# A change to a kernel

A Trainium2 kernel in raw Bass. Each change is traced through the code before it is run; then its result is given, and at the end why.

## The inputs

From the reference program:

~~~python
kernel_name = 'mk_conv_preact_d1_conv_nchw256_4d78be'
~~~

The reference program's inputs, by name, type and shape:

~~~text
x: float32 [4, 256, 64, 64]
L0_conv_ln1_w: float32 [256]
L0_conv_ln1_b: float32 [256]
L0_conv_ln2_w: float32 [256]
L0_conv_ln2_b: float32 [256]
L0_conv_qkv1_w: float32 [768, 256]
L0_conv_proj1_w: float32 [256, 256]
L0_conv_proj1_b: float32 [256]
L0_conv_qkv2_w: float32 [768, 256]
L0_conv_proj2_w: float32 [256, 256]
L0_conv_proj2_b: float32 [256]
L0_conv_qkv3_w: float32 [768, 256]
L0_conv_proj3_w: float32 [256, 256]
L0_conv_proj3_b: float32 [256]
L0_conv_tc_conv_w: float32 [256, 256]
L0_conv_tc_conv_b: float32 [256]
L0_conv_tc_bn1_g: float32 [256]
L0_conv_tc_bn1_b: float32 [256]
L0_conv_tc_pool_w: float32 [256, 256]
L0_conv_tc_bn2_g: float32 [256]
L0_conv_tc_bn2_b: float32 [256]
L0_conv_tc_trans_w: float32 [256, 1280]
L0_conv_tc_trans_b: float32 [256]
L0_conv_tc_bn3_g: float32 [256]
L0_conv_tc_bn3_b: float32 [256]
L0_conv_mlp_c1_w: float32 [1024, 256]
L0_conv_mlp_c1_b: float32 [1024]
L0_conv_mlp_bn1_g: float32 [1024]
L0_conv_mlp_bn1_b: float32 [1024]
L0_conv_mlp_dw_w: float32 [1024, 1, 3, 3]
L0_conv_mlp_dw_b: float32 [1024]
L0_conv_mlp_bn2_g: float32 [1024]
L0_conv_mlp_bn2_b: float32 [1024]
L0_conv_mlp_c2_w: float32 [256, 1024]
L0_conv_mlp_c2_b: float32 [256]
L0_conv_mlp_bn3_g: float32 [256]
L0_conv_mlp_bn3_b: float32 [256]
~~~

## The kernel

This version passes the check below. Parts that the changes do not touch are left out, as marked.

~~~python
from contextlib import ExitStack
import concourse.bass as bass
# ... lines 3 to 8 stand in the diff
B, C, H, W = 4, 256, 64, 64
HID = 4 * C
P = 128
CT = C // P
HT = HID // P
PX = H * W
CH_ROWS = 8
CHUNK = CH_ROWS * W
NCH = H // CH_ROWS
HEADS, HD = 8, C // 8
PAIRS = HEADS // 2
QB, KB = 8, 10
NQ, NK = QB * QB, KB * KB
HALO = 3
EPS = 1e-5
START = 1
# ... lines 25 to 31 stand in the diff
        n = len(range(px, W, r))
        starts = list(range(0, n - QB + 1, QB))
        if starts[-1] + QB < n:
            starts.append(n - QB)
# ... lines 36 to 40 left out
def runs_of(r):
    starts = [c0 for c0, _ in blocks_of(r)]
    out, i = [], 0
    while i < len(starts):
        n, d = 1, QB * r
        while i + n < len(starts) and starts[i + n] - starts[i + n - 1] == d:
            n += 1
        out.append((i, n, starts[i], d))
        i += n
    return out
BLOCKS = {r: blocks_of(r) for r in (1, 2, 3)}
NBMAX = 9
KBANK = 512 // NK
STRIP_BASE = {1: 0, 2: 8, 3: 16}
BLOCK_BASE = {1: 0, 2: 8 * len(BLOCKS[1]), 3: 8 * len(BLOCKS[1]) + 8 * len(BLOCKS[2])}
STRIPS_PER_B = 25
BLOCKS_PER_B = BLOCK_BASE[3] + 9 * len(BLOCKS[3])
TAIL_STRIPS = NCH + 1
VECS = ["ln1_w", "ln1_b", "ln2_w", "ln2_b", "proj1_b", "proj2_b", "proj3_b", "tc_conv_b", "tc_bn1_g", "tc_bn1_b",
# ... lines 60 to 67 left out
CONST_COLS = _at
def build(nc, x, wqkv, wproj, wtrans, wconv, wpool, wc1, wc2, wdw, vecs, hvecs, consts, out):
    with ExitStack() as ctx:
        def sb(name, shape, dt=F32):
            return ctx.enter_context(nc.sbuf_tensor(name, shape, dt))
# ... lines 73 to 79 stand in the diff
        tsum_w = sb("tsum_w", [P, CT, C])
        c1_w = sb("c1_w", [P, CT, HID])
        c2_w = sb("c2_w", [P, HT, C])
        dw_w = sb("dw_w", [P, HT, 9])
        vec = sb("vec", [P, len(VECS), CT])
        hvec = sb("hvec", [P, len(HVECS), HT])
        V = {n: vec[:, i, :] for i, n in enumerate(VECS)}
# ... lines 87 to 90 left out
        identb = sb("identb", [P, P], BF16)
        pair_b = sb("pair_b", [NQ, P], BF16)
        mask_b = sb("mask_b", [NQ, 4 * NK], BF16)
# ... lines 94 to 112 stand in the diff
        sq = work[:, 0:2 * CHUNK].rearrange("p (a n) -> p a n", a=2)
        std = work[:, 1024:1536]
# ... lines 115 to 121 stand in the diff
        gt = [gflat[:, o + i * CHUNK:o + (i + 1) * CHUNK] for i in range(2)]; o += 2 * CHUNK
        cv = [gflat[:, o + i * CHUNK:o + (i + 1) * CHUNK] for i in range(2)]; o += 2 * CHUNK
# ... lines 124 to 135 stand in the diff
        s1, s2, s3, f3 = sm(0), sm(2), sm(4), sm(6)
        b1c, bias0, fb, tb3 = sm(8), sm(10), sm(12), sm(14)
        hb, hs1, hs2 = sm(16, HT), sm(24, HT), sm(32, HT)
        eps = sm(40, 1)
        ps = sb("ps", [P, 24])
# ... lines 141 to 159 stand in the diff
        cen2_ready, sq2_done, var2_ready, std2_done, rs2_done, n2_done = (sem(n) for n in ("cen2_ready", "sq2_done", "var2_ready", "std2_done", "rs2_done", "n2_done"))
        xv = x.rearrange("b (t p) h w -> b p t (h w)", p=P)
        x4 = x.rearrange("b (t p) h w -> b p t h w", p=P)
# ... lines 163 to 175 stand in the diff
                sp.wait_ge(fin_done, (b * TAIL_STRIPS + s) * CT + START)
                row = s * CH_ROWS - 1 + k0
                for t in range(CT):
                    sp.dma_start(xr[:, t, k0:k1, :], x4[b, :, t, bass.ds(row, k1 - k0), :]).then_inc(xr_in, 16)
                sp.wait_ge(fin_done, (b * TAIL_STRIPS + s + 1) * CT + START)
# ... lines 181 to 186 stand in the diff
                sp.wait_ge(out_sent, b * (TAIL_STRIPS * CT * 16) + START)
                sp.dma_start(pool_w, wpool).then_inc(pw_in, 16)
                sp.dma_start(t4_w, wtrans[:, 8:10, :]).then_inc(pw_in, 16)
                sp.wait_ge(acc_added, (b + 1) * STRIPS_PER_B * CT + START)
                residual(b, 0, 1, CH_ROWS)
                with sp.Fori(1, NCH) as s:
                    residual(b, s, 0, CH_ROWS)
                residual(b, NCH, 0, 1)
# ... lines 195 to 203 stand in the diff
            nc.gpsimd.memset(n1p[:], 0.0).then_inc(pads_zero, 1)
            pool.wait_ge(pads_zero, 3)
            def settle():
                pool.sem_inc(pool_passed, 1)
            def affine1(b, m, s):
                n = (b * NCH + s) * HT + m
                pool.wait_ge(gelu1_done, n + 1 + START)
                settle()
                nc.gpsimd.tensor_scalar(hs[:, m, 2:KB, 1:W + 1], gt[m % 2].rearrange("p (r w) -> p r w", r=CH_ROWS),
                                        hs1[:, m:m + 1], HV["mlp_bn1_b"][:, m:m + 1], ALU.mult, ALU.add).then_inc(h_done, 1)
            def shift(b, m, s):
# ... lines 215 to 217 left out
                nc.gpsimd.tensor_copy(hs[:, m, 0:2, 1:W + 1], hs[:, m, CH_ROWS:KB, 1:W + 1]).then_inc(shift_done, 1)
            def strip(b, s):
                for m in range(HT):
                    if isinstance(s, int):
                        pass
                    else:
                        pool.wait_ge(shift_done, (b * NCH + s) * HT + START)
                    affine1(b, m, s)
                    if m >= 1:
                        shift(b, m - 1, s)
                shift(b, HT - 1, s)
            with pool.Fori(0, B) as b:
# ... lines 230 to 237 stand in the diff
                pool.wait_ge(shift_done, (b + 1) * NCH * HT + START)
                settle()
# ... lines 240 to 246 stand in the diff
            mm = nc.tensor.matmul
            pe.wait_ge(w_in, 10 * 16)
            for i in range(3):
# ... lines 250 to 290 left out
            def front(b, c):
# ... lines 292 to 297 left out
                last.then_inc(cen_ready, 1)
                pe.wait_ge(xc_done, n + START)
# ... lines 300 to 302 left out
                last.then_inc(conv_ready, 1)
                pe.wait_ge(sq_done, n + 1 + START)
                pe.wait_ge(std_done, n + START)
                for k in range(CT):
                    last = mm(bank[2][:, :], meanm, sq[:, k, :], start=(k == 0), stop=(k == CT - 1))
                last.then_inc(var_ready, 1)
                pe.wait_ge(acc_init, n + START)
                for t in range(CT):
                    for k in range(CT):
                        mm(bank[5 + t][:, :], tsum_w[:, k, t * P:(t + 1) * P], gc[k], start=(k == 0), stop=False)
                pe.wait_ge(xc_done, n + 1 + START)
                for t in range(CT):
# ... lines 315 to 395 stand in the diff
                    if 0 <= i - 2 < nb:
                        weigh(i - 2)
                    if 0 <= i - 3 < nb:
# ... lines 399 to 408 stand in the diff
                n = b * NCH + s
                f = b * TAIL_STRIPS + s
                tc = [acc[:, k, bass.ds(s * CH_ROWS, CH_ROWS), :] for k in range(CT)] if fresh else None
# ... lines 412 to 424 left out
                def up(m):
                    q = n * HT + m
                    if m >= 2:
                        pe.wait_ge(gelu1_done, q - 1 + START)
# ... lines 429 to 448 left out
            with pe.Fori(0, B) as b:
                gn_and_pool(b)
                with pe.Fori(0, NCH) as c:
# ... lines 452 to 460 stand in the diff
                    tail(b, s, 0, CH_ROWS, True)
# ... lines 462 to 468 stand in the diff
            v = nc.vector
            dve.wait_ge(w_in, 10 * 16)
            nchain = [0]
            def link(ins):
                nchain[0] += 1
                ins.then_inc(gn_chain, 1)
                dve.wait_ge(gn_chain, nchain[0])
# ... lines 476 to 484 left out
            v.tensor_copy(left_b[:].rearrange("p j n -> p (j n)"), cc("left")[0:96, :])
            for i in range(2):
                v.tensor_copy(right_b[:, i, :], cc("right")[0:96, :])
# ... lines 488 to 493 stand in the diff
            link(v.tensor_scalar(hs2, HV["mlp_bn2_g"], BN_SCALE, None, ALU.mult))
            link(v.tensor_tensor(b1c, s1, V["tc_conv_b"], ALU.mult))
            link(v.tensor_tensor(b1c, b1c, V["tc_bn1_b"], ALU.add))
# ... lines 497 to 508 left out
            v.tensor_scalar(dw_w[:, :, 4:5], dw_w[:, :, 4:5], 1.0, None, ALU.add).then_inc(setup_v, 2)
            dve.wait_ge(setup_v, 3)
# ... lines 511 to 513 left out
            def group_norm(b):
                cnt = [0]
                def step(ins):
# ... lines 517 to 535 left out
                dve.wait_ge(gstd_done, b + 1 + START)
# ... lines 537 to 542 left out
                v.tensor_tensor(pg, pin, gr, ALU.mult).then_inc(g_ready, 1)
                dve.wait_ge(pool_ready, b + 1 + START)
                step(v.tensor_tensor(pv_, bank[7][:, 8:10], s2, ALU.mult))
                step(v.tensor_tensor(pv_, pv_, V["tc_bn2_b"], ALU.add))
                v.tensor_scalar(pv_, pv_, 0.0, None, ALU.max).then_inc(pool_done, 1)
                dve.wait_ge(tbias_ready, b + 1 + START)
                step(v.tensor_tensor(tb3, bank[7][:, 16:18], bias0, ALU.add))
                step(v.tensor_tensor(tb3, tb3, s3, ALU.mult))
                v.tensor_tensor(tb3, tb3, V["tc_bn3_b"], ALU.add).then_inc(tb3_done, 1)
                return cnt[0]
            GN_STEPS = 13
            def front(b, c):
                n = b * NCH + c
# ... lines 556 to 562 stand in the diff
                dve.wait_ge(init_ready, n + 1 + START)
# ... lines 564 to 594 stand in the diff
                        dve.wait_ge(mt_ready, bc0 + i - 1 + START)
                    v.tensor_reduce(mx[:, i % 2, :], bank[i % 2][:, 0:4 * NK].rearrange("p (j n) -> p j n", j=PAIRS), AX_X, ALU.max).then_inc(max_done, 1)
                def copy_max(i):
# ... lines 598 to 604 stand in the diff
                    v.reciprocal(rec[:, i % 2, :], o_[:, :, 64]).then_inc(rec_done, 1)
                    dve.wait_ge(rec_done, bc0 + i + 1 + START)
                    if i >= 2:
                        dve.wait_ge(at_ready, bc0 + i - 1 + START)
# ... lines 609 to 612 left out
                    last.then_inc(norm_done, 1)
                def copy_out(i):
                    c0, skip = BLOCKS[r][i]
                    dve.wait_ge(at_ready, bc0 + i + 1 + START)
                    if i == 0:
                        dve.wait_ge(comp_ready, sc * CT + START)
                    c0, skip = BLOCKS[r][i]
                    a = c0 + skip * r
# ... lines 621 to 628 stand in the diff
                        copy_max(i - 1)
                    if 0 <= i - 2 < nb:
# ... lines 631 to 641 stand in the diff
                if fresh:
                    dve.wait_ge(std2_done, n + 1 + START)
                    v.reciprocal(rstd, std).then_inc(rs2_done, 1)
# ... lines 645 to 649 left out
                for m in range(HT):
                    q = f * HT + m
                    if fresh:
                        dve.wait_ge(h_done, n * HT + m + 1 + START)
                    elif m == 0:
                        dve.wait_ge(hs_zero, b * 2 + 2 + START)
# ... lines 656 to 660 left out
                    for k in range(9):
                        win = hs[:, m, k0 + k // 3:k1 + k // 3, k % 3:k % 3 + W]
                        if k == 0:
                            v.tensor_scalar(cvm, win, dw_w[:, m, 0:1], HV["mlp_dw_b"][:, m:m + 1], ALU.mult, ALU.add).then_inc(tap_done, 1)
                        else:
                            dve.wait_ge(tap_done, q * 9 + k + START)
                            v.scalar_tensor_tensor(cvm, win, dw_w[:, m, k:k + 1], cvm, ALU.mult, ALU.add).then_inc(tap_done, 1)
                dve.wait_ge(c2_ready, (f + 1) * HT + START)
                for t in range(CT):
                    o_ = obv[:, t, k0:k1, :]
                    dve.wait_ge(out_sent, f * CT * 16 + START)
                    v.scalar_tensor_tensor(o_, bank[5 + t][:, k0 * W:k1 * W].rearrange("p (r w) -> p r w", r=k1 - k0), f3[:, t:t + 1],
                                           acc[:, t, bass.ds(s * CH_ROWS - 1 + k0, k1 - k0), :], ALU.mult, ALU.add).then_inc(res_done, 1)
                dve.wait_ge(xr_in, (f + 1) * CT * 16)
                for t in range(CT):
                    o_ = obv[:, t, k0:k1, :]
                    dve.wait_ge(res_done, f * CT + t + 1 + START)
                    v.scalar_tensor_tensor(o_, o_, fb[:, t:t + 1], xr[:, t, k0:k1, :], ALU.add, ALU.add).then_inc(fin_done, 1)
            with dve.Fori(0, B) as b:
# ... lines 680 to 705 stand in the diff
            act.wait_ge(setup_v, 3)
            def group_std(b):
                act.wait_ge(gn_chain, b * 13 + GN_BASE + 6)
                fn(gsd, gt2, ACT.Sqrt).then_inc(gstd_done, 1)
            def front(b, c):
                n = b * NCH + c
                act.wait_ge(cen_ready, n + 1 + START)
                act.wait_ge(var_ready, n + START)
                for t in range(CT):
                    last = fn(sq[:, t, :], bank[t][:, :], ACT.Square)
                last.then_inc(sq_done, 1)
                act.wait_ge(conv_ready, n + 1 + START)
                act.wait_ge(init_ready, n + START)
                for t in range(CT):
                    last = fn(xc[:, t, :], bank[3 + t][:, :], ACT.Relu, bias=b1c[:, t:t + 1], scale=s1[:, t:t + 1])
                last.then_inc(xc_done, 1)
                act.wait_ge(var_ready, n + 1 + START)
# ... lines 723 to 765 stand in the diff
                if fresh:
                    if isinstance(s, int):
                        act.wait_ge(acc_added, (b + 1) * STRIPS_PER_B * CT + START)
                        act.wait_ge(tb3_done, b + 1 + START)
# ... lines 770 to 780 left out
                    fn(std, bank[2][:, :], ACT.Sqrt, bias=eps).then_inc(std2_done, 1)
                def gelu1(m):
# ... lines 783 to 786 left out
                    else:
                        act.wait_ge(h_done, n * HT + START)
                    if isinstance(s, int) and m == 0:
                        act.wait_ge(hs_zero, b * 2 + 1 + START)
                    fn(gt[m % 2], bank[3 + m % 2][:, :], ACT.Gelu, bias=hb[:, m:m + 1]).then_inc(gelu1_done, 1)
                def gelu2(m):
# ... lines 793 to 796 left out
                    fn(h2[m % 2][:, k0 * W:k1 * W], cv[m % 2][:, k0 * W:k1 * W], ACT.Gelu).then_inc(gelu2_done, 1)
# ... lines 798 to 803 left out
            GN_BASE = SETUP_LINKS
            with act.Fori(0, B) as b:
# ... lines 806 to 819 stand in the diff
    def put(name, a):
        c[:a.shape[0], CO[name][0]:CO[name][0] + a.shape[1]] = a
# ... lines 822 to 877 left out
~~~

## The check

Each version is built for the chip and then run in the instruction-level simulator with its race detector on. The run must end, and the outputs must be finite and agree with the reference within bounds. A version can fail by a data race, a semaphore race, a deadlock, NaN or inf, wrong values, a read of memory that it has not written, or a refusal by the build. The simulator fills memory that was never written with NaN and refuses most reads of bytes that still belong to an earlier tile. The race detector takes semaphore waits and drains, with what follows from them, as order. Queue order serves between TensorE's matmuls and transposes, except in the row-tile case below; on another engine it does not order a compute instruction's write after an earlier compute instruction's read, whatever the distance. It also counts as data races, when nothing orders them, two engines on one PSUM bank and 32-partition quadrant, reads included; two matmuls from different row tiles of one tiling mode into one bank and quadrant; and two Pool instructions in which different Q7 cores both read or both write the same 16 partitions, the cores being counted from each operand's start partition. A wait on an engine's compute instruction covers its earlier compute instructions. Most reads of SBUF or PSUM bytes last written under another tensor's name are refused, padding included.

## Change 1, to the kernel above

~~~diff
--- before.py
+++ after.py
@@ -3,6 +3,7 @@
 from concourse import mybir
 F32 = mybir.dt.float32
 BF16 = mybir.dt.bfloat16
+F16 = mybir.dt.float16
 ALU = mybir.AluOpType
 ACT = mybir.ActivationFunctionType
 AX_X = mybir.AxisListType.X
@@ -25,7 +26,8 @@
 BN_SCALE = (1.0 + EPS) ** -0.5
 ROWS3 = 3 * 3 * QB
 N1H, N1W = ROWS3 + 2 * HALO, W + 2 * HALO
-STRIPS = {1: 8, 2: 8, 3: 9}
+LOOPS = {1: ((2 * QB, 0), (2 * QB, QB), 3), 2: ((2 * QB, 0), (2 * QB, 1), 3), 3: ((3 * QB, 0), (3 * QB, 1), 2)}
+REST = {1: (6 * QB, 7 * QB), 2: (6 * QB, 6 * QB + 1), 3: (6 * QB, 6 * QB + 1, 2, 3 * QB + 2, 6 * QB + 2)}
 def blocks_of(r):
     out = []
     for px in range(r):
@@ -73,7 +75,7 @@
         def sem(name):
             return ctx.enter_context(nc.semaphore(name))
         bank = [ctx.enter_context(nc.psum_tensor(f"bank{i}", [P, 512], F32)) for i in range(8)]
-        qkv_w = sb("qkv_w", [P, 3, CT, 3 * C])
+        qkv_w = sb("qkv_w", [P, 2, 3, CT, 3 * C], F16)
         comp_w = sb("comp_w", [P, 3, 2, C])
         conv_w = sb("conv_w", [P, CT, C])
         t0_w = sb("t0_w", [P, CT, C])
@@ -94,19 +96,25 @@
         left_b = sb("left_b", [96, 4, NK], BF16)
         right_b = sb("right_b", [96, 2, P], BF16)
         g = sb("g", [P, CT, PX])
-        n1p = sb("n1p", [P, CT, N1H, N1W])
+        n1p = sb("n1p", [P, 2, CT, N1H, N1W], F16)
         acc = sb("acc", [P, CT, ROWS3, W])
-        KW = NBMAX * NK
-        work = sb("work", [P, 2 * KW + 2 * KW + 2 * CHUNK + 3 * PAIRS * 65 + 2 * 512])
-        o = 0
-        nbk = work[:, o:o + 2 * KW].rearrange("p (k i n) -> p k i n", k=CT, i=NBMAX); o += 2 * KW
-        ks = work[:, o:o + 2 * KW].rearrange("p (k i n) -> p k i n", k=CT, i=NBMAX); o += 2 * KW
-        attn = work[:, o:o + 2 * CHUNK].rearrange("p (a r w) -> p a r w", a=2, r=CH_ROWS); o += 2 * CHUNK
-        vb = [work[0:NK, o + i * PAIRS * 65:o + (i + 1) * PAIRS * 65].rearrange("p (j c) -> p j c", j=PAIRS)
-              for i in range(3)]
-        o += 3 * PAIRS * 65
-        pb = [work[0:NK, o + i * 512:o + (i + 1) * 512] for i in range(2)]
-        qd = sb("qd", [P, CT, NBMAX, 4, NQ])
+        KW = 2 * CT * NBMAX * NK // 2
+        QW = 2 * CT * NBMAX * 4 * NQ // 2
+        VW = PAIRS * 65
+        gflat = g[:].rearrange("p a n -> p (a n)")
+        work = sb("work", [P, 3 * KW + 2 * CHUNK + VW])
+        def blocks16(a):
+            return a.bitcast(F16).rearrange("p (s k i n) -> p s k i n", s=2, k=CT, i=NBMAX)
+        qd0 = sb("qd0", [P, QW])
+        nbk = [blocks16(work[:, 0:KW]), blocks16(work[:, KW:2 * KW])]
+        ks = [blocks16(work[:, 2 * KW:3 * KW]), blocks16(gflat[:, QW:QW + KW])]
+        qd = [a.bitcast(F16).rearrange("p (s t i h q) -> p s t i h q", s=2, t=CT, i=NBMAX, h=4) for a in (qd0[:], gflat[:, 0:QW])]
+        attn = work[:, 3 * KW:3 * KW + 2 * CHUNK].rearrange("p (a r w) -> p a r w", a=2, r=CH_ROWS)
+        o = QW + KW
+        pb = [gflat[0:NK, o + i * 512:o + (i + 1) * 512] for i in range(2)]
+        o += 2 * 512
+        vb = [a.rearrange("p (j c) -> p j c", j=PAIRS) for a in (
+            gflat[0:NK, o:o + VW], gflat[0:NK, o + VW:o + 2 * VW], work[0:NK, 3 * KW + 2 * CHUNK:3 * KW + 2 * CHUNK + VW])]
         mx = sb("mx", [P, 2, PAIRS], BF16)
         rec = sb("rec", [P, 2, PAIRS])
         an = sb("an", [P, 2, PAIRS, HD])
@@ -115,7 +123,6 @@
         rstd = work[:, 1536:2048]
         nt = work[:, 2048:3072].rearrange("p (a n) -> p a n", a=2)
         xc = work[:, 3072:4096].rearrange("p (a n) -> p a n", a=2)
-        gflat = g[:].rearrange("p a n -> p (a n)")
         HSW = W + 2
         hs = gflat[:, 0:HT * KB * HSW].rearrange("p (m r w) -> p m r w", m=HT, r=KB)
         o = HT * KB * HSW
@@ -124,12 +131,14 @@
         h2 = [sq[:, i, :] for i in range(2)]
         xr = work[:, 3072:4096].rearrange("p (t r w) -> p t r w", t=CT, r=CH_ROWS)
         obv = work[:, 4096:5120].rearrange("p (t r w) -> p t r w", t=CT, r=CH_ROWS)
-        pr_w = n1p[:].rearrange("p a r w -> p (a r w)")[:, 0:3 * CT * C].rearrange("p (i k c) -> p i k c", i=3, k=CT)
-        tr_w = n1p[:].rearrange("p a r w -> p (a r w)")[:, 1536:1536 + 10 * C].rearrange("p (k c) -> p k c", k=10)
-        cst = n1p[:].rearrange("p a r w -> p (a r w)")[:, 4096:4096 + CONST_COLS]
+        stage = n1p[:].rearrange("p s a r w -> p (s a r w)").bitcast(F32)
+        qkv32 = gflat[:, 0:3 * CT * 3 * C].rearrange("p (i k c) -> p i k c", i=3, k=CT)
+        pr_w = stage[:, 0:3 * CT * C].rearrange("p (i k c) -> p i k c", i=3, k=CT)
+        tr_w = stage[:, 1536:1536 + 10 * C].rearrange("p (k c) -> p k c", k=10)
+        cst = stage[:, 4096:4096 + CONST_COLS]
         pool_w = work[:, 4096:4608].rearrange("p (k c) -> p k c", k=CT)
         t4_w = work[:, 4608:5120].rearrange("p (k c) -> p k c", k=CT)
-        st = sb("st", [P, CT, NCH, 6])
+        st = work[:, 0:CT * NCH * 6].rearrange("p (t c n) -> p t c n", t=CT, c=NCH)
         mv = sb("mv", [P, CT, 2])
         def sm(i, n=CT):
             return small[:, i:i + n]
@@ -141,19 +150,21 @@
         gstat = ps[:, 0:4]; gm = ps[:, 4:6]; gr = ps[:, 6:8]; gnb = ps[:, 8:10]; pg = ps[:, 10:12]; pv_ = ps[:, 12:14]
         gt2 = ps[:, 14:16]; gsd = ps[:, 16:18]; pin = ps[:, 18:20]
         w_in, setup_v, setup_p = sem("w_in"), sem("setup_v"), sem("setup_p")
-        pool_passed, pe_passed, dve_passed = sem("pool_passed"), sem("pe_passed"), sem("dve_passed")
+        pool_passed, pe_passed, dve_passed, act_passed = sem("pool_passed"), sem("pe_passed"), sem("dve_passed"), sem("act_passed")
         pads_zero, pw_in = sem("pads_zero"), sem("pw_in")
         x_in, stats, group_ready, gstd_done, g_ready = sem("x_in"), sem("stats"), sem("group_ready"), sem("gstd_done"), sem("g_ready")
         gn_chain, pool_ready, pool_done, tbias_ready = sem("gn_chain"), sem("pool_ready"), sem("pool_done"), sem("tbias_ready")
         tb3_done = sem("tb3_done")
         cen_ready, sq_done, var_ready, std_done, rs_done = sem("cen_ready"), sem("sq_done"), sem("var_ready"), sem("std_done"), sem("rs_done")
+        affine_done, n1_high = sem("affine_done"), sem("n1_high")
         n_done, n1_done = sem("n_done"), sem("n1_done")
         conv_ready, xc_done, init_ready, acc_init = sem("conv_ready"), sem("xc_done"), sem("init_ready"), sem("acc_init")
-        strip_in, qk_ready, dq_done, aq_done = sem("strip_in"), sem("qk_ready"), sem("dq_done"), sem("aq_done")
+        strip_in, piece_ready, hi_done, lo_done = sem("strip_in"), sem("piece_ready"), sem("hi_done"), sem("lo_done")
         v_ready, v_copied, s_ready, max_done = sem("v_ready"), sem("v_copied"), sem("s_ready"), sem("max_done")
         mt_ready, mt_copied, st_ready, exp_done = sem("mt_ready"), sem("mt_copied"), sem("st_ready"), sem("exp_done")
         pv_ready, rec_done, norm_done, at_ready, at_copied = sem("pv_ready"), sem("rec_done"), sem("norm_done"), sem("at_ready"), sem("at_copied")
         comp_ready, acc_added = sem("comp_ready"), sem("acc_added")
+        qd_zero = sem("qd_zero")
         hs_zero, t_done = sem("hs_zero"), sem("t_done")
         c1_ready, gelu1_done, h_done, tap_done, shift_done = sem("c1_ready"), sem("gelu1_done"), sem("h_done"), sem("tap_done"), sem("shift_done")
         gelu2_done, c2_ready, res_done, fin_done, xr_in, out_sent = sem("gelu2_done"), sem("c2_ready"), sem("res_done"), sem("fin_done"), sem("xr_in"), sem("out_sent")
@@ -163,13 +174,33 @@
         out4 = out.rearrange("b (t p) h w -> b p t h w", p=P)
         def halves(nb):
             return (0, KBANK), (KBANK, nb)
+        PIECES = (("q", 0, 0), ("q", 1, 0), ("k", 0, 0), ("k", 0, 1), ("k", 1, 0), ("k", 1, 1))
+        def piece_steps(nb):
+            return {3: 0, 4: 1, 6: 2, nb: 3, nb + 1: 4, nb + 2: 5}
+        def copies(nb, step):
+            return range(3 * step, min(nb, 3 * step + 3)) if step < 3 else ()
+        def walk(eng, b, first, strip):
+            first(b)
+            for r in (1, 2, 3):
+                one, two, steps = LOOPS[r]
+                base = STRIP_BASE[r]
+                with eng.Fori(0, steps) as p:
+                    strip(b, base, p * 2, 0, r, r, p * two[0] + two[1], p * one[0] + one[1])
+                    strip(b, base, p * 2 + 1, 1, r, r, p * one[0] + (one[0] + one[1]), p * two[0] + two[1])
+                rest = REST[r]
+                for n, row in enumerate(rest):
+                    if n + 1 < len(rest):
+                        nxt = (r, rest[n + 1])
+                    else:
+                        nxt = (r + 1, LOOPS[r + 1][0][1]) if r < 3 else None
+                    strip(b, base, 2 * steps + n, n % 2, r, *(nxt or (None, None)), row)
         block = ctx.enter_context(nc.Block())
         @block.sync
         def _(sp):
             for q in (out_sent,):
                 sp.sem_inc(q, START)
             for dst, src in ((pr_w, wproj), (tr_w, wtrans), (cst, consts), (vec[:], vecs), (hvec[:], hvecs),
-                             (qkv_w[:], wqkv), (conv_w[:], wconv), (c1_w[:], wc1), (c2_w[:], wc2),
+                             (qkv32, wqkv), (conv_w[:], wconv), (c1_w[:], wc1), (c2_w[:], wc2),
                              (dw_w[:], wdw)):
                 sp.dma_start(dst, src).then_inc(w_in, 16)
             def residual(b, s, k0, k1):
@@ -181,6 +212,7 @@
                 for t in range(CT):
                     sp.dma_start(out4[b, :, t, bass.ds(row, k1 - k0), :], obv[:, t, k0:k1, :]).then_inc(out_sent, 16)
             with sp.Fori(0, B) as b:
+                sp.wait_ge(setup_v, 3)
                 sp.wait_ge(fin_done, b * TAIL_STRIPS * CT + START)
                 for t in range(CT):
                     sp.dma_start(g[:, t, :], xv[b, :, t, :]).then_inc(x_in, 16)
@@ -195,9 +227,9 @@
             sp.wait_ge(out_sent, B * TAIL_STRIPS * CT * 16 + START)
         @block.gpsimd
         def _(pool):
-            for q in (h_done, shift_done, hs_zero):
+            for q in (h_done, shift_done, hs_zero, qd_zero):
                 pool.sem_inc(q, START)
-            nc.gpsimd.memset(qd[:], 0.0).then_inc(pads_zero, 1)
+            nc.gpsimd.memset(qd0[:], 0.0).then_inc(pads_zero, 1)
             nc.gpsimd.memset(acc[:], 0.0).then_inc(pads_zero, 1)
             pool.wait_ge(setup_v, 1)
             pool.wait_ge(setup_p, 2)
@@ -230,8 +262,11 @@
                 pool.wait_ge(init_ready, (b + 1) * NCH + START)
                 pool.wait_ge(var_ready, (b + 1) * NCH + START)
                 settle()
-                nc.gpsimd.memset(hs, 0.0).then_inc(hs_zero, 1)
-                pool.wait_ge(hs_zero, b * 2 + 1 + START)
+                nc.gpsimd.memset(gflat[:, 0:QW], 0.0).then_inc(qd_zero, 1)
+                pool.wait_ge(acc_added, (b + 1) * STRIPS_PER_B * CT + START)
+                settle()
+                nc.gpsimd.memset(hs[:, :, :, 0:HSW:HSW - 1], 0.0)
+                nc.gpsimd.memset(hs[:, :, 0:2, 1:W + 1], 0.0).then_inc(hs_zero, 1)
                 strip(b, 0)
                 with pool.Fori(1, NCH) as s:
                     strip(b, s)
@@ -240,7 +275,7 @@
                 nc.gpsimd.memset(hs[:, :, 2:3, :], 0.0).then_inc(hs_zero, 1)
         @block.tensor
         def _(pe):
-            for q in (cen_ready, var_ready, conv_ready, init_ready, group_ready, pool_ready, tbias_ready, qk_ready,
+            for q in (cen_ready, var_ready, conv_ready, init_ready, group_ready, pool_ready, tbias_ready, piece_ready,
                       v_ready, s_ready, mt_ready, st_ready, pv_ready, at_ready, comp_ready, cen2_ready, var2_ready,
                       c1_ready, c2_ready):
                 pe.sem_inc(q, START)
@@ -315,81 +350,84 @@
                     for k in range(CT):
                         last = mm(bank[5 + t][:, :], t0_w[:, k, t * P:(t + 1) * P], xc[:, k, :], start=False, stop=(k == CT - 1))
                 last.then_inc(init_ready, 1)
-            def strip(b, s, r):
-                sc = b * STRIPS_PER_B + STRIP_BASE[r] + s
+            def piece(sc, par, r, n):
+                kind, t, half = PIECES[n]
+                nb, x = len(BLOCKS[r]), nbk[par]
+                pe.wait_ge(lo_done, sc * 6 + n + START)
+                def inner(s, k, i0, i1):
+                    return x[:, s, k, i0:i1, :].rearrange("p i (y x) -> p i y x", y=KB)[:, :, 1:1 + QB, 1:1 + QB]
+                def product(to, col, moving):
+                    for m, (s, k) in enumerate([(s, k) for s in ((0, 0), (0, 1), (1, 0)) for k in range(CT)]):
+                        last = mm(to, qkv_w[:, s[0], r - 1, k, col:col + P], moving(s[1], k), start=(m == 0), stop=(m == 5))
+                    return last
+                if kind == "q":
+                    last = product(bank[3][:, :], t * P, lambda s, k: inner(s, k, 0, 8))
+                else:
+                    i0, i1 = halves(nb)[half]
+                    last = product(bank[3][:, 0:(i1 - i0) * NK], C + t * P, lambda s, k: x[:, s, k, i0:i1, :].rearrange("p i n -> p (i n)"))
+                    if half == 1 and nb > 8:
+                        last = product(bank[3][:, 448:512], t * P, lambda s, k: inner(s, k, 8, 9))
+                last.then_inc(piece_ready, 1)
+            def first(b):
+                pe.wait_ge(strip_in, b * STRIPS_PER_B + 1 + START)
+                for n in range(6):
+                    piece(b * STRIPS_PER_B, 0, 1, n)
+            def strip(b, base, s, par, r, nxt, nxt_row, row0):
+                sc = b * STRIPS_PER_B + (s + base)
                 nb = len(BLOCKS[r])
-                bc0 = b * BLOCKS_PER_B + BLOCK_BASE[r] + s * nb
-                wr = qkv_w[:, r - 1]
-                def inner(k, i0, i1):
-                    return nbk[:, k, i0:i1, :].rearrange("p i (y x) -> p i y x", y=KB)[:, :, 1:1 + QB, 1:1 + QB]
-                pe.wait_ge(strip_in, sc + 1 + START)
-                pe.wait_ge(at_copied, bc0 + START)
-                for t in range(CT):
-                    for k in range(CT):
-                        last = mm(bank[t][:, :], wr[:, k, t * P:(t + 1) * P], inner(k, 0, 8), start=(k == 0), stop=(k == CT - 1))
-                    last.then_inc(qk_ready, 1)
-                for half in range(2):
-                    i0, i1 = halves(nb)[half]
-                    for t in range(CT):
-                        for k in range(CT):
-                            last = mm(bank[4 + t + 2 * half][:, 0:(i1 - i0) * NK], wr[:, k, C + t * P:C + (t + 1) * P],
-                                      nbk[:, k, i0:i1, :].rearrange("p i n -> p (i n)"), start=(k == 0), stop=(k == CT - 1))
-                        if half == 1 and nb > 8:
-                            for k in range(CT):
-                                last = mm(bank[4 + t + 2 * half][:, 448:512], wr[:, k, t * P:(t + 1) * P], inner(k, 8, 9),
-                                          start=(k == 0), stop=(k == CT - 1))
-                        last.then_inc(qk_ready, 1)
-                pe.wait_ge(acc_added, sc * CT + START)
+                bc0 = b * BLOCKS_PER_B + (s * nb + BLOCK_BASE[r])
+                x, q, kk = nbk[par], qd[par], ks[par]
                 def values(i):
-                    if i >= 1:
-                        pe.wait_ge(v_copied, bc0 + i + START)
-                    for k in range(CT):
-                        last = mm(bank[2][0:NK, 0:C], nbk[:, k, i, :], wr[:, k, 2 * C:3 * C],
-                                  start=(k == 0), stop=(k == CT - 1))
+                    pe.wait_ge(v_copied, bc0 + i + START)
+                    if i == 0:
+                        pe.wait_ge(acc_added, sc * CT + START)
+                    for m, (s0, s1, k) in enumerate([(0, 0, 0), (0, 1, 0), (0, 0, 1), (0, 1, 1), (1, 0, 0), (1, 0, 1)]):
+                        last = mm(bank[2][0:NK, 0:C], x[:, s0, k, i, :], qkv_w[:, s1, r - 1, k, 2 * C:3 * C], start=(m == 0), stop=(m == 5))
                     last.then_inc(v_ready, 1)
                 def scores(i):
                     if i == 0:
-                        pe.wait_ge(dq_done, sc + 1 + START)
-                        pe.wait_ge(aq_done, sc + 1 + START)
-                    if i >= 2:
-                        pe.wait_ge(max_done, bc0 + i - 1 + START)
+                        pe.wait_ge(lo_done, (sc + 1) * 6 + START)
+                    pe.wait_ge(max_done, bc0 + max(i - 1, 0) + START)
                     mm(bank[i % 2][:, 0:4 * NK], pair_b[:], mask_b[:], start=True, stop=False)
                     for j in range(PAIRS):
                         t, u = j // 2, j % 2
                         last = mm(bank[i % 2][:, j * NK:(j + 1) * NK],
-                                  qd[:, t, i, 2 * u:2 * u + 2, :].rearrange("p h q -> p (h q)"), ks[:, t, i, :], start=False, stop=(j == PAIRS - 1))
+                                  q[:, 0, t, i, 2 * u:2 * u + 2, :].rearrange("p h q -> p (h q)"), kk[:, 0, t, i, :], start=False, stop=(j == PAIRS - 1))
                     last.then_inc(s_ready, 1)
                 def turn_max(i):
                     pe.wait_ge(max_done, bc0 + i + 1 + START)
-                    if i >= 1:
-                        pe.wait_ge(mt_copied, bc0 + i + START)
-                    nc.tensor.transpose(bank[3][0:PAIRS, 0:P // 2].bitcast(BF16), mx[:, i % 2, :], identb[:]).then_inc(mt_ready, 1)
+                    if i == 0:
+                        pe.wait_ge(acc_added, sc * CT + START)
+                    pe.wait_ge(at_copied, bc0 + max(i - 2, 0) + START)
+                    nc.tensor.transpose(bank[7][0:PAIRS, 128:128 + P // 2].bitcast(BF16), mx[:, i % 2, :], identb[:]).then_inc(mt_ready, 1)
                 def scores_t(i):
                     bk = bank[4 + i % 2]
                     pe.wait_ge(mt_copied, bc0 + i + 1 + START)
-                    if i >= 2:
-                        pe.wait_ge(exp_done, bc0 + i - 1 + START)
+                    pe.wait_ge(exp_done, bc0 + max(i - 1, 0) + START)
                     for t in range(CT):
-                        mm(bk[0:NK, t * 256:(t + 1) * 256], ks[:, t, i, :], qd[:, t, i].rearrange("p h q -> p (h q)"),
-                           start=(t == 0), stop=False)
+                        for m, (s0, s1) in enumerate([(0, 0), (0, 1), (1, 0)]):
+                            mm(bk[0:NK, t * 256:(t + 1) * 256], kk[:, s0, t, i, :], q[:, s1, t, i].rearrange("p h q -> p (h q)"),
+                               start=(t == 0 and m == 0), stop=False)
                     for j in range(PAIRS):
                         last = mm(bk[0:NK, j * P:(j + 1) * P], left_b[:, j, :], right_b[:, i % 2, :], start=False, stop=(j == PAIRS - 1))
                     last.then_inc(st_ready, 1)
                 def weigh(i):
                     pe.wait_ge(exp_done, bc0 + i + 1 + START)
-                    if i >= 1:
-                        pe.wait_ge(norm_done, bc0 + i + START)
+                    pe.wait_ge(norm_done, bc0 + i + START)
                     for j in range(PAIRS):
                         last = mm(bank[6][:, j * 65:(j + 1) * 65], pb[i % 2][:, j * P:(j + 1) * P], vb[i % 3][:, j, :], start=True, stop=True)
                     last.then_inc(pv_ready, 1)
                 def turn_out(i):
                     pe.wait_ge(norm_done, bc0 + i + 1 + START)
-                    if i >= 1:
+                    pe.wait_ge(mt_copied, bc0 + min(i + 3, nb) + START)
+                    if i + 2 >= nb:
                         pe.wait_ge(at_copied, bc0 + i + START)
                     nc.tensor.transpose(bank[7][:, 0:P], an[:, i % 2].rearrange("p j c -> p (j c)"), ident).then_inc(at_ready, 1)
+                values(0)
                 for i in range(nb + 3):
+                    if i + 1 < nb:
+                        values(i + 1)
                     if i < nb:
-                        values(i)
                         scores(i)
                     if 0 <= i - 1 < nb:
                         turn_max(i - 1)
@@ -399,10 +437,14 @@
                         turn_out(i - 3)
                     if 0 <= i - 1 < nb:
                         scores_t(i - 1)
+                    if nxt and i in piece_steps(nb):
+                        if piece_steps(nb)[i] == 0:
+                            pe.wait_ge(strip_in, sc + 2 + START)
+                        piece(sc + 1, 1 - par, nxt, piece_steps(nb)[i])
                 pe.wait_ge(at_copied, bc0 + nb + START)
                 for t in range(CT):
                     for hp in range(2):
-                        last = mm(bank[2 + t][:, :], comp_w[:, r - 1, hp, t * P:(t + 1) * P],
+                        last = mm(bank[(2, 7)[t]][:, :], comp_w[:, r - 1, hp, t * P:(t + 1) * P],
                                   attn[:, hp].rearrange("p r w -> p (r w)"), start=(hp == 0), stop=(hp == 1))
                     last.then_inc(comp_ready, 1)
             def tail(b, s, k0, k1, fresh):
@@ -452,9 +494,7 @@
                     front(b, c)
                 pe.wait_ge(acc_init, (b + 1) * NCH + START)
                 pe.sem_inc(pe_passed, 1)
-                for r in (1, 2, 3):
-                    with pe.Fori(0, STRIPS[r]) as s:
-                        strip(b, s, r)
+                walk(pe, b, first, strip)
                 pe.wait_ge(acc_added, (b + 1) * STRIPS_PER_B * CT + START)
                 tail(b, 0, 1, CH_ROWS, True)
                 with pe.Fori(1, NCH) as s:
@@ -462,7 +502,7 @@
                 tail(b, NCH, 0, 1, False)
         @block.vector
         def _(dve):
-            for q in (stats, g_ready, pool_done, tb3_done, rs_done, n_done, acc_init, strip_in, dq_done, max_done,
+            for q in (stats, g_ready, pool_done, tb3_done, rs_done, n_done, n1_high, n1_done, acc_init, lo_done, max_done,
                       mt_copied, rec_done, norm_done, at_copied, acc_added, tap_done, res_done, fin_done, rs2_done,
                       n2_done):
                 dve.sem_inc(q, START)
@@ -488,6 +528,11 @@
             v.tensor_copy(t0_w[:].rearrange("p k c -> p (k c)"), tr_w[:, 0:2, :].rearrange("p k c -> p (k c)"))
             link(v.tensor_tensor(tsum_w[:], tr_w[:, 2:4, :], tr_w[:, 4:6, :], ALU.add))
             v.tensor_tensor(tsum_w[:], tsum_w[:], tr_w[:, 6:8, :], ALU.add).then_inc(setup_v, 1)
+            for i in range(3):
+                last = v.tensor_copy(qkv_w[:, 0, i], qkv32[:, i])
+            link(last)
+            for i in range(3):
+                v.tensor_tensor(qkv_w[:, 1, i], qkv32[:, i], qkv_w[:, 0, i], ALU.subtract)
             for dst, n in ((s1, "tc_bn1_g"), (s2, "tc_bn2_g"), (s3, "tc_bn3_g"), (f3, "mlp_bn3_g")):
                 v.tensor_scalar(dst, V[n], BN_SCALE, None, ALU.mult)
             v.tensor_scalar(hs1, HV["mlp_bn1_g"], BN_SCALE, None, ALU.mult)
@@ -556,7 +601,7 @@
                 dve.wait_ge(std_done, n + 1 + START)
                 v.reciprocal(rstd, std).then_inc(rs_done, 1)
                 dve.wait_ge(rs_done, n + 1 + START)
-                dve.wait_ge(n1_done, n * CT + START)
+                dve.wait_ge(n1_done, n + START)
                 for t in range(CT):
                     last = v.tensor_tensor(nt[:, t, :], bank[t][:, :], rstd, ALU.mult)
                 last.then_inc(n_done, 1)
@@ -564,31 +609,43 @@
                 for t in range(CT):
                     last = v.tensor_copy(acc[:, t, bass.ds(c * CH_ROWS, CH_ROWS), :], bank[5 + t][:, :].rearrange("p (r w) -> p r w", r=CH_ROWS))
                 last.then_inc(acc_init, 1)
-            def strip(b, s, row0, r):
-                sc = b * STRIPS_PER_B + STRIP_BASE[r] + s
+                dve.wait_ge(affine_done, n + 1 + START)
+                rows = [[n1p[:, h, t, bass.ds(c * CH_ROWS + HALO, CH_ROWS), HALO:HALO + W] for t in range(CT)] for h in range(2)]
+                nr = [nt[:, t, :].rearrange("p (r w) -> p r w", r=CH_ROWS) for t in range(CT)]
+                for t in range(CT):
+                    last = v.tensor_copy(rows[0][t], nr[t])
+                last.then_inc(n1_high, 1)
+                dve.wait_ge(n1_high, n + 1 + START)
+                for t in range(CT):
+                    last = v.tensor_tensor(rows[1][t], nr[t], rows[0][t], ALU.subtract)
+                last.then_inc(n1_done, 1)
+            def low_part(sc, par, r, n):
+                kind, t, half = PIECES[n]
                 nb = len(BLOCKS[r])
-                bc0 = b * BLOCKS_PER_B + BLOCK_BASE[r] + s * nb
-                dve.wait_ge(v_ready, bc0 + START)
-                for k in range(CT):
-                    for i0, n, c0, d in runs_of(r):
-                        for i in range(n):
-                            a = c0 + i * d + HALO - r
-                            last = v.tensor_copy(nbk[:, k, i0 + i, :].rearrange("p (y x) -> p y x", y=KB),
-                                                 n1p[:, k, bass.ds(row0 + HALO - r, KB, r), a:a + (KB - 1) * r + 1:r])
-                last.then_inc(strip_in, 1)
-                dve.wait_ge(qk_ready, sc * 6 + 1 + START)
-                for h in range(4):
-                    hp = slice(HD * h, HD * h + HD)
-                    v.tensor_copy(qd[hp, 0, 0:8, h, :], bank[0][hp, :].rearrange("p (i q) -> p i q", q=NQ))
-                for half in range(2):
-                    i0, i1 = halves(nb)[half]
-                    dve.wait_ge(qk_ready, sc * 6 + 3 + 2 * half + START)
-                    last = v.tensor_copy(ks[:, 0, i0:i1, :].rearrange("p i n -> p (i n)"), bank[4 + 2 * half][:, 0:(i1 - i0) * NK])
-                if nb > 8:
+                q, kk = qd[par], ks[par]
+                dve.wait_ge(hi_done, sc * 6 + n + 1 + START)
+                def queries(i0, i1, psum):
                     for h in range(4):
                         hp = slice(HD * h, HD * h + HD)
-                        last = v.tensor_copy(qd[hp, 0, 8, h, :], bank[6][hp, 448:512])
-                last.then_inc(dq_done, 1)
+                        last = v.tensor_tensor(q[hp, 1, t, i0:i1, h, :], psum[hp, :].rearrange("p (i q) -> p i q", q=NQ), q[hp, 0, t, i0:i1, h, :], ALU.subtract)
+                    return last
+                if kind == "q":
+                    last = queries(0, 8, bank[3])
+                else:
+                    i0, i1 = halves(nb)[half]
+                    n_ = (i1 - i0) * NK
+                    last = v.tensor_tensor(kk[:, 1, t, i0:i1, :].rearrange("p i n -> p (i n)"), bank[3][:, 0:n_],
+                                           kk[:, 0, t, i0:i1, :].rearrange("p i n -> p (i n)"), ALU.subtract)
+                    if half == 1 and nb > 8:
+                        last = queries(8, 9, bank[3][:, 448:512])
+                last.then_inc(lo_done, 1)
+            def first(b):
+                for n in range(6):
+                    low_part(b * STRIPS_PER_B, 0, 1, n)
+            def strip(b, base, s, par, r, nxt, nxt_row, row0):
+                sc = b * STRIPS_PER_B + (s + base)
+                nb = len(BLOCKS[r])
+                bc0 = b * BLOCKS_PER_B + (s * nb + BLOCK_BASE[r])
                 def take_max(i):
                     dve.wait_ge(s_ready, bc0 + i + 1 + START)
                     if i >= 2:
@@ -598,7 +655,7 @@
                     dve.wait_ge(mt_ready, bc0 + i + 1 + START)
                     if i >= 2:
                         dve.wait_ge(st_ready, bc0 + i - 1 + START)
-                    v.tensor_copy(right_b[0:PAIRS, i % 2, :], bank[3][0:PAIRS, 0:P // 2].bitcast(BF16)).then_inc(mt_copied, 1)
+                    v.tensor_copy(right_b[0:PAIRS, i % 2, :], bank[7][0:PAIRS, 128:128 + P // 2].bitcast(BF16)).then_inc(mt_copied, 1)
                 def normalise(i):
                     dve.wait_ge(pv_ready, bc0 + i + 1 + START)
                     o_ = bank[6][:, 0:PAIRS * 65].rearrange("p (j c) -> p j c", j=PAIRS)
@@ -621,8 +678,6 @@
                     v.tensor_copy(attn[:, :, :, a:c0 + (QB - 1) * r + 1:r],
                                   bank[7][:, 0:P].rearrange("p (e y x) -> p e y x", e=2, y=QB)[:, :, :, skip:]).then_inc(at_copied, 1)
                 for i in range(nb + 3):
-                    if 0 <= i - 1 < nb and i - 1 >= 0:
-                        pass
                     if i < nb:
                         take_max(i)
                     if 0 <= i - 1 < nb:
@@ -631,11 +686,15 @@
                         normalise(i - 2)
                     if 0 <= i - 3 < nb:
                         copy_out(i - 3)
+                    if nxt and i - 1 in piece_steps(nb):
+                        low_part(sc + 1, 1 - par, nxt, piece_steps(nb)[i - 1])
+                if nxt:
+                    low_part(sc + 1, 1 - par, nxt, 5)
                 for t in range(CT):
                     dve.wait_ge(comp_ready, sc * CT + t + 1 + START)
                     dve.wait_ge(acc_added, sc * CT + t + START)
                     a = acc[:, t, bass.ds(row0, QB, r), :]
-                    v.tensor_tensor(a, bank[2 + t][:, :].rearrange("p (r w) -> p r w", r=QB), a, ALU.add).then_inc(acc_added, 1)
+                    v.tensor_tensor(a, bank[(2, 7)[t]][:, :].rearrange("p (r w) -> p r w", r=QB), a, ALU.add).then_inc(acc_added, 1)
             def tail(b, s, k0, k1, fresh):
                 n = b * NCH + s
                 f = b * TAIL_STRIPS + s
@@ -680,26 +739,19 @@
                 assert group_norm(b) == GN_STEPS
                 with dve.Fori(0, NCH) as c:
                     front(b, c)
-                dve.wait_ge(n1_done, (b + 1) * NCH * CT + START)
+                dve.wait_ge(n1_done, (b + 1) * NCH + START)
                 dve.wait_ge(init_ready, (b + 1) * NCH + START)
                 dve.wait_ge(acc_init, (b + 1) * NCH + START)
                 for i in range(3):
                     v.memset(vb[i][:, :, 64:65], 1.0)
-                with dve.Fori(0, STRIPS[1]) as s:
-                    strip(b, s, s * QB, 1)
-                with dve.Fori(0, 4) as by:
-                    with dve.Fori(0, 2) as py:
-                        strip(b, by * 2 + py, by * (2 * QB) + py, 2)
-                with dve.Fori(0, 3) as by:
-                    with dve.Fori(0, 3) as py:
-                        strip(b, by * 3 + py, by * (3 * QB) + py, 3)
+                walk(dve, b, first, strip)
                 tail(b, 0, 1, CH_ROWS, True)
                 with dve.Fori(1, NCH) as s:
                     tail(b, s, 0, CH_ROWS, True)
                 tail(b, NCH, 0, 1, False)
         @block.scalar
         def _(act):
-            for q in (gstd_done, sq_done, xc_done, std_done, n1_done, aq_done, v_copied, exp_done, gelu1_done,
+            for q in (gstd_done, sq_done, xc_done, std_done, affine_done, hi_done, strip_in, v_copied, exp_done, gelu1_done,
                       gelu2_done, t_done, sq2_done, std2_done):
                 act.sem_inc(q, START)
             fn = nc.scalar.activation
@@ -723,43 +775,68 @@
                 act.wait_ge(rs_done, n + START)
                 fn(std, bank[2][:, :], ACT.Sqrt, bias=eps).then_inc(std_done, 1)
                 act.wait_ge(n_done, n + 1 + START)
-                act.wait_ge(pads_zero, 3)
-                for t in range(CT):
-                    fn(n1p[:, t, bass.ds(c * CH_ROWS + HALO, CH_ROWS), HALO:HALO + W],
-                       nt[:, t, :].rearrange("p (r w) -> p r w", r=CH_ROWS), ACT.Identity,
-                       scale=V["ln1_w"][:, t:t + 1], bias=V["ln1_b"][:, t:t + 1]).then_inc(n1_done, 1)
-            def strip(b, s, r):
-                sc = b * STRIPS_PER_B + STRIP_BASE[r] + s
+                for t in range(CT):
+                    last = fn(nt[:, t, :], nt[:, t, :], ACT.Identity, scale=V["ln1_w"][:, t:t + 1], bias=V["ln1_b"][:, t:t + 1])
+                last.then_inc(affine_done, 1)
+            def copy_blocks(par, r, row0, blocks):
+                for i in blocks:
+                    a = BLOCKS[r][i][0] + HALO - r
+                    last = fn(nbk[par][:, :, :, i, :].rearrange("p s k (y x) -> p (s k) y x", y=KB),
+                              n1p[:, :, :, bass.ds(row0 + HALO - r, KB, r), a:a + (KB - 1) * r + 1:r].rearrange("p s k y x -> p (s k) y x"), ACT.Copy)
+                return last
+            def high_part(sc, par, r, n):
+                kind, t, half = PIECES[n]
                 nb = len(BLOCKS[r])
-                bc0 = b * BLOCKS_PER_B + BLOCK_BASE[r] + s * nb
-                act.wait_ge(qk_ready, sc * 6 + 2 + START)
-                for h in range(4):
-                    hp = slice(HD * h, HD * h + HD)
-                    fn(qd[hp, 1, 0:8, h, :], bank[1][hp, :].rearrange("p (i q) -> p i q", q=NQ), ACT.Copy)
-                for half in range(2):
-                    i0, i1 = halves(nb)[half]
-                    act.wait_ge(qk_ready, sc * 6 + 4 + 2 * half + START)
-                    last = fn(ks[:, 1, i0:i1, :].rearrange("p i n -> p (i n)"), bank[5 + 2 * half][:, 0:(i1 - i0) * NK], ACT.Copy)
-                if nb > 8:
+                q, kk = qd[par], ks[par]
+                act.wait_ge(piece_ready, sc * 6 + n + 1 + START)
+                def queries(i0, i1, psum):
                     for h in range(4):
                         hp = slice(HD * h, HD * h + HD)
-                        last = fn(qd[hp, 1, 8, h, :], bank[7][hp, 448:512], ACT.Copy)
-                last.then_inc(aq_done, 1)
+                        last = fn(q[hp, 0, t, i0:i1, h, :], psum[hp, :].rearrange("p (i q) -> p i q", q=NQ), ACT.Copy)
+                    return last
+                if kind == "q":
+                    last = queries(0, 8, bank[3])
+                else:
+                    i0, i1 = halves(nb)[half]
+                    last = fn(kk[:, 0, t, i0:i1, :].rearrange("p i n -> p (i n)"), bank[3][:, 0:(i1 - i0) * NK], ACT.Copy)
+                    if half == 1 and nb > 8:
+                        last = queries(8, 9, bank[3][:, 448:512])
+                last.then_inc(hi_done, 1)
+            def first(b):
+                act.wait_ge(n1_done, (b + 1) * NCH + START)
+                act.wait_ge(init_ready, (b + 1) * NCH + START)
+                act.sem_inc(act_passed, 1)
+                copy_blocks(0, 1, 0, range(len(BLOCKS[1]))).then_inc(strip_in, 1)
+                for n in range(6):
+                    high_part(b * STRIPS_PER_B, 0, 1, n)
+                act.wait_ge(qd_zero, b + 1 + START)
+            def strip(b, base, s, par, r, nxt, nxt_row, row0):
+                sc = b * STRIPS_PER_B + (s + base)
+                nb = len(BLOCKS[r])
+                bc0 = b * BLOCKS_PER_B + (s * nb + BLOCK_BASE[r])
                 def copy_v(i):
                     act.wait_ge(v_ready, bc0 + i + 1 + START)
-                    if i >= 3:
-                        act.wait_ge(pv_ready, bc0 + i - 2 + START)
+                    act.wait_ge(pv_ready, bc0 + max(i - 2, 0) + START)
                     fn(vb[i % 3][:, :, 0:64], bank[2][0:NK, 0:C].rearrange("p (j c) -> p j c", j=PAIRS), ACT.Copy).then_inc(v_copied, 1)
                 def exps(i):
                     act.wait_ge(st_ready, bc0 + i + 1 + START)
                     if i >= 2:
                         act.wait_ge(pv_ready, bc0 + i - 1 + START)
                     fn(pb[i % 2], bank[4 + i % 2][0:NK, :], ACT.Exp, scale=HD ** -0.5).then_inc(exp_done, 1)
-                for i in range(nb + 1):
-                    if i < nb:
-                        copy_v(i)
-                    if i >= 1:
+                copy_v(0)
+                for i in range(nb + 3):
+                    if i + 1 < nb:
+                        copy_v(i + 1)
+                    if 0 <= i - 1 < nb:
                         exps(i - 1)
+                    if nxt:
+                        todo = copies(len(BLOCKS[nxt]), i)
+                        if todo:
+                            last = copy_blocks(1 - par, nxt, nxt_row, todo)
+                            if todo[-1] + 1 == len(BLOCKS[nxt]):
+                                last.then_inc(strip_in, 1)
+                        if i in piece_steps(nb):
+                            high_part(sc + 1, 1 - par, nxt, piece_steps(nb)[i])
             def tail(b, s, k0, k1, fresh):
                 n = b * NCH + s
                 f = b * TAIL_STRIPS + s
@@ -806,14 +883,12 @@
                 group_std(b)
                 with act.Fori(0, NCH) as c:
                     front(b, c)
-                for r in (1, 2, 3):
-                    with act.Fori(0, STRIPS[r]) as s:
-                        strip(b, s, r)
+                walk(act, b, first, strip)
                 tail(b, 0, 1, CH_ROWS, True)
                 with act.Fori(1, NCH) as s:
                     tail(b, s, 0, CH_ROWS, True)
                 tail(b, NCH, 0, 1, False)
-SETUP_LINKS = 7
+SETUP_LINKS = 8
 def constants():
     import numpy as np
     c = np.zeros((P, CONST_COLS), np.float32)
~~~

### Trace

1. Inventory, in diff order.
- F16 added; `LOOPS` and `REST` replace `STRIPS`.
- `qkv_w` and `n1p` become high/low F16 pairs.
- `work` is re-laid: `nbk[0]` 0:1800, `nbk[1]` 1800:3600, `ks[0]` 3600:5400, `attn` 5400:6424, `vb[2]` 6424:6684.
- `gflat` gets `qd[1]` 0:4608, `ks[1]` 4608:6408, `pb` 6408:7432, `vb[0:2]` to 7952.
- `st` moves to `work[:, 0:96]`; `qkv32` stages in `g`.
- New semaphores: `affine_done`, `n1_high`, `piece_ready`, `hi_done`, `lo_done`, `qd_zero`, `act_passed`.
- Projections for the next strip run as six pieces through bank 3. The max transpose moves to bank 7, columns 128:192. Composition uses banks 2 and 7.
- Pool zeroes `qd[1]` and later only the edges of `hs`. `SETUP_LINKS` becomes 8.

2. Space. `qkv_w` stays 18432 B, `n1p` 43680 B and `qd0` 18432 B. `work` goes from 6428 to 6684 floats (+1024 B) and `st` frees 384 B, so growth is 640 B. The visible large tensors sum to roughly 206 KB of about 212,800 B, and the visible small ones add about 4.4 KB. Some declarations are left out, so the total cannot be closed. `gflat` ends at 7952 of 8192.

3. Setup. Does the x DMA overwrite `qkv32` too early? `sp.wait_ge(setup_v, 3)` waits for DVE's `dw_w` instruction, which follows the subtract into `qkv_w[:, 1]`. The subtract follows `link(last)`, so the high half is complete. One link is added, matching 7 to 8.

4. `walk` by hand.
- r=1: rows 0,8,16,24,32,40, then 48,56.
- r=2: 0,1,16,17,32,33, then 48,49.
- r=3: 0,1,24,25, then 48,49,2,26,50.
- Counts are 8, 8, 9, total 25. Parity restarts at 0 after an odd parity each time, and the last loop trip's next row is 48 in all three cases. The largest n1p row is 50+27=77 of 78.

5. Front. ACT updates `nt` in place after `n_done` and raises `affine_done`. DVE writes the high rows, waits for `n1_high`, writes the low rows and raises `n1_done` once per chunk. Its next `nt` write waits `n1_done, n + START`, and START for `n1_done` now comes from DVE. No cycle: ACT reaches the affine without needing DVE's later work.

6. Removed: `act.wait_ge(pads_zero, 3)`. Is DVE's write of `n1p` ordered after Pool's memset? DVE also copies into `acc`, which Pool zeroes, and no printed front line orders that. In the passing code an unprinted DVE or PE wait must therefore reach `pads_zero`. Whether its value is 3 is in left-out lines, so this stays a residual risk and not a finding.

7. `st` over `sq`. ACT's first Square comes after its own wait on `gn_chain` ... `+ 6`, which feeds `gt2` and so follows the statistics. For b=1 the tail's `h2` reads end before `c2_ready`, which DVE awaited.

8. `first(b)`. ACT waits for all `n1_done` and `init_ready`, so `sq`, `std`, `nt` and `xc` are dead when `nbk[0]` is written. PE reads of `g` are also over, which frees `ks[1]`, `pb` and `vb`. DVE's ones in `vb` follow the same waits.

9. `qd[1]` zeroes. Pool clears `gflat[:, 0:QW]` after the front. ACT waits `qd_zero, b + 1 + START` before strip 0, where `qd[1]` is first written. `qd0` is never aliased, so its zeroes last.

10. Reuse of `nbk[1-par]`. ACT copies blocks at step 0 after `copy_v(0)`, which waits on this strip's first `v_ready`. PE's earlier reads for the previous strip are covered. `high_part` likewise follows a `piece_ready` issued in this strip.

11. Pieces. For nb=8 the steps are 3,4,6,8,9,10; for nb=9 they are 3,4,6,9,10,11. Copies finish at step 2 and PE waits `strip_in, sc + 2` at step 3. Piece 1 at step 4 waits for `lo_done` of piece 0, which DVE issues at its step 4 after `take_max(4)`, `copy_max(3)`, `normalise(2)` and `copy_out(1)`; PE has issued all their producers earlier in step 4. Piece 5 at nb+2 needs piece 4's low part at DVE step nb+2, after `copy_out(nb-1)`, whose transpose precedes it. No cycle. Bank 3 is written only after `lo_done`, and DVE reads only after `hi_done`.

12. Bank 7 is touched by PE and DVE. `turn_max(5)` at step 6 waits `at_copied` 3, i.e. `copy_out(2)`, which DVE runs after `copy_max(4)`. `turn_out(3)` at step 6 waits `mt_copied` 6, i.e. `copy_max(5)`, after `copy_out(2)`. For i=1, `scores_t(0)` already waited for `copy_max(0)`. At the end, `turn_out(7)` with nb=8 waits `mt_copied` 8 and `at_copied` 7. Composition waits all copies, and the next strip's `turn_max(0)` waits `acc_added`. Every pair is ordered.

13. Other banks. Banks 0/1 use `max_done` i-1, banks 4/5 `exp_done` i-1, bank 6 `norm_done` i. Bank 2 for composition follows `exp_done` nb, after ACT's last `copy_v`. `vb[i%3]` waits `pv_ready` i-2. `copy_v(I+1)` needs `weigh(I-2)`, and PE reaches that with `v_copied` only to I+1, already met.

14. Accumulation. The piece group for block 8 starts at column 448 after the first group ended; the Trainium skill's PSUM page says `first_mm` clears bits and not data, so columns 0:400 survive. In `scores_t` one start clears the bank, and t=1 then overwrites. Three of four high/low products are kept, adequate in precision. The max uses high parts only, and the same shift cancels in the softmax.

15. `hs`. Edge columns 0 and 65 and rows 0:2 are zeroed after `acc_added`; rows 2:10 are written by `affine1`. The removed Pool wait concerned overlap, but `affine1` writes disjoint elements. `shift` overwrites rows 0:2; its waits are left out, but DVE's taps follow `h_done`, which covers the memset. The earlier `qd[1]` memset is ordered through ACT's wait and `acc_added`.

16. Legality. `low_part` has one PSUM and one SBUF input on the same partitions. ACT's merged `(s k)` has stride 900 repeated four times, so it is regular. Pool touches SBUF only.

17. Weighing. Nothing printed breaks an order, value or count. The riskiest new access is bank 7 shared by two transposes and two copies, closed by `mt_copied, bc0 + min(i + 3, nb)` and `at_copied, bc0 + max(i - 2, 0)`. Residual risk lies in the unseen `pads_zero` wait and the tight space. The forecast is a pass.

Verdict before the run: it passes the check (chance of passing: 77 in 100).

### Result

The version passed the check.

## Why change 1 passed

A near version failed with a data race:

~~~text
PsumBankConflict: PSUM bank conflict (core 0): PE WRITE(bank7) and the earlier DVE READ(bank7) both use PSUM bank 7, partitions 0-31, and nothing orders them: the earlier instruction is DVE instruction #223 and engine PE is only synchronized with DVE instructions through #222.
Prior Instruction I-7657 : DVE TensorCopy wait:S[at_ready]>=R[DVE_tmp_7588] out=[dt.float32@work_set+5440:[[6684, 128], [64, 16], [1, 8]]] in=[dt.float32@bank7_set:[[512, 128], [1, 128]]]  update:S[at_copied]++1
[cut]
~~~

From that version to this one:

~~~diff
--- before.py
+++ after.py
@@ -267,5 +267,5 @@
                 settle()
                 nc.gpsimd.memset(hs[:, :, :, 0:HSW:HSW - 1], 0.0)
-                nc.gpsimd.memset(hs[:, :, 0:2, :], 0.0).then_inc(hs_zero, 1)
+                nc.gpsimd.memset(hs[:, :, 0:2, 1:W + 1], 0.0).then_inc(hs_zero, 1)
                 strip(b, 0)
                 with pool.Fori(1, NCH) as s:
@@ -421,4 +421,6 @@
                     pe.wait_ge(norm_done, bc0 + i + 1 + START)
                     pe.wait_ge(mt_copied, bc0 + min(i + 3, nb) + START)
+                    if i + 2 >= nb:
+                        pe.wait_ge(at_copied, bc0 + i + START)
                     nc.tensor.transpose(bank[7][:, 0:P], an[:, i % 2].rearrange("p j c -> p (j c)"), ident).then_inc(at_ready, 1)
                 values(0)
~~~

The easiest place to break is bank 7, which PE's `turn_max` and `turn_out` write and DVE's `copy_max` and `copy_out` read. `turn_out(i)` must come after `copy_out(i-1)`. The `norm_done` wait reaches only `normalise(i)`, which DVE issues just before `copy_out(i-1)` in the same trip.

While i + 3 <= nb, `mt_copied, bc0 + min(i + 3, nb)` reaches `copy_max(i+2)`, one DVE trip later, so it covers that read. From i = nb - 2 the minimum clamps. With nb = 8, `turn_out(6)` waits for the eighth copy, `copy_max(7)`, and DVE runs `copy_out(5)` after it and after `normalise(6)`. Only `if i + 2 >= nb: pe.wait_ge(at_copied, bc0 + i + START)` demands six output copies there.

The near version lacks that pair of lines. Its message blames DVE `#223`, with input bank 7, output `work_set+5440` and update `at_copied`. `attn` starts at 5400 and block 5 of r = 1 at column 40, so this is `copy_out(5)`. The message does not name the PE write; likely it is `turn_out(6)`, and `#222` likely `normalise(6)`.

The rule, two engines on one bank and quadrant with nothing ordering them, comes from the message. The Trainium skill's PSUM page gives the same hazard on hardware.

The trace in hindsight. The forecast was right. Step 12 decided it, by tracing bank 7 and noting for the end that `turn_out(7)` "waits `mt_copied` 8 and `at_copied` 7". It did not run `turn_out(6)`, the first trip that needs the conditional wait.

Step 17 is false where bank 7 is "closed by" `mt_copied, bc0 + min(i + 3, nb)` and the `max(i - 2, 0)` wait. For nb = 8 and i = 6 these leave `copy_out(5)` uncovered; `at_copied, bc0 + i + START` inside `if i + 2 >= nb` closes it.

Step 6 inferred an unprinted wait that reaches `pads_zero`, step 2 could not total the space, and step 15 left the waits of `shift` open. The pass settles these for the build and the simulator.

To carry over. When a wait borrows order from a later instruction through a clamped count such as `min(i + 3, nb)`, run the first trip at which the clamp bites, and check whether the read to be covered stands before or after the instruction that the count reaches.
